# Graph attention over sorted edges, with residual and layer normalisation

A Trainium2 kernel in Tile, and a series of changes to it. Each change is traced through the code, then its result is given.

The kernel runs over 406 batches of up to four 128-edge tiles. Gathers issued by GpSimd fetch K and V rows (in the first 12 batches x rows, which are then projected) into kvrows tiles, TensorE expands Q by one-hot matmuls and projects edge attributes, VectorE forms scores and messages, ScalarE takes the exponential, and one-hot matmuls sum the messages into PSUM windows. In chosen batches the fourth tile is not gathered: its x columns are copied out of `xT_sb` into an xcol tile, multiplied by `wkv_sb` into a colkv tile, and copied into kvrows. The stages of successive batches are interleaved in one Python loop, and `fill()` slips single steps of the Q table (`q_rows`) and of the layernorms of finished windows between them. Tile's slots and semaphores order the engines, and from iteration 12 the loop runs inside `tc.manual_schedule()`.

## The reference

~~~python
import numpy as np
import jax
import jax.numpy as jnp
def _softmax(x, axis=-1):
    return jax.nn.softmax(x, axis=axis)
def _gelu(x):
    return jax.nn.gelu(x, approximate=True)
def _silu(x):
    return jax.nn.silu(x)
def _sigmoid(x):
    return jax.nn.sigmoid(x)
def _layernorm(x, axis=-1, eps=1e-05):
    m = jnp.mean(x, axis=axis, keepdims=True)
    v = jnp.var(x, axis=axis, keepdims=True)
    return (x - m) / jnp.sqrt(v + eps)
def _scatter_add(tgt, idx, src, axis=0):
    return tgt.at[idx].add(src)
def _segment_sum(src, seg, n):
    return jax.ops.segment_sum(src, seg, n)
kernel_name = 'mk_gnn_resnorm_d1_gnn_r8_db2771'
def setup_inputs(seed: int=0):
    np.random.seed(seed)
    _w = jnp.asarray
    def _rec_inputs():
        import jax
        import jax.numpy as jnp
        _gk = jax.random.key(seed)
        x = -0.000202 + 1 * jax.random.normal(jax.random.fold_in(_gk, 1), (6250, 128), jnp.float32)
        _s = jax.random.randint(jax.random.fold_in(_gk, 2), (100000,), 0, 6250, jnp.int32)
        _d = jax.random.randint(jax.random.fold_in(_gk, 3), (100000,), 0, 6250, jnp.int32)
        _loop = jnp.arange(6250, dtype=jnp.int32)
        src = jnp.concatenate([_s, _d, _loop])
        dst = jnp.concatenate([_d, _s, _loop])
        _o = jnp.argsort(dst, stable=True)
        src = src[_o]
        dst = dst[_o]
        edge_attr_128 = -6.47781e-05 + 0.999943 * jax.random.normal(jax.random.fold_in(_gk, 11), (206250, 128), jnp.float32)
        return (x, src, dst, edge_attr_128)
    x, src, dst, edge_attr_128 = _rec_inputs()
    def _L0_gnn_setup():
        import jax, jax.numpy as jnp
        import numpy as np
        N_NODES = 6250
        N_EDGES = 200000
        DIM_H = 128
        N_HEADS = 8
        OUT_DIM = DIM_H // N_HEADS
        key = jax.random.key(seed)
        ks = jax.random.split(key, 7)
        scale = 1.0 / np.sqrt(DIM_H)
        return {'h': jax.random.normal(ks[0], (N_NODES, DIM_H), dtype=jnp.float32), 'edge_attr': jax.random.normal(ks[1], (N_EDGES, DIM_H), dtype=jnp.float32), 'WQ': jax.random.normal(ks[2], (DIM_H, DIM_H), dtype=jnp.float32) * scale, 'WK': jax.random.normal(ks[3], (DIM_H, DIM_H), dtype=jnp.float32) * scale, 'WV': jax.random.normal(ks[4], (DIM_H, DIM_H), dtype=jnp.float32) * scale, 'WE': jax.random.normal(ks[5], (DIM_H, DIM_H), dtype=jnp.float32) * scale, 'edge_index': jax.random.randint(ks[6], (2, N_EDGES), 0, N_NODES, dtype=jnp.int64)}
    _L0_gnn_all = _L0_gnn_setup()
    _L0_gnn_in = {k: v for k, v in _L0_gnn_all.items() if k in ('WQ', 'WK', 'WV', 'WE')}
    del _L0_gnn_all
    return {'x': x, 'src': src, 'dst': dst, 'edge_attr_128': edge_attr_128, 'L0_gnn_WQ': _L0_gnn_in['WQ'], 'L0_gnn_WK': _L0_gnn_in['WK'], 'L0_gnn_WV': _L0_gnn_in['WV'], 'L0_gnn_WE': _L0_gnn_in['WE']}
def reference(x, src, dst, edge_attr_128, L0_gnn_WQ, L0_gnn_WK, L0_gnn_WV, L0_gnn_WE):
    import jax
    import jax.numpy as jnp
    def _L0_gnn_ref(h, edge_attr, WQ, WK, WV, WE, edge_index):
        import jax, jax.numpy as jnp
        import numpy as np
        N_NODES = 6250
        N_EDGES = 200000
        DIM_H = 128
        N_HEADS = 8
        OUT_DIM = DIM_H // N_HEADS
        N = h.shape[0]
        H, D = (N_HEADS, OUT_DIM)
        Qh = (h @ WQ).reshape(N, H, D)
        Kh = (h @ WK).reshape(N, H, D)
        Vh = (h @ WV).reshape(N, H, D)
        Eh = (edge_attr @ WE).reshape(-1, H, D)
        src, dst = (edge_index[0], edge_index[1])
        inv_sqrt_d = 1.0 / np.sqrt(D).astype(np.float32)
        score = jnp.einsum('ehd,ehd,ehd->eh', Kh[src], Qh[dst], Eh) * inv_sqrt_d
        score = jnp.exp(jnp.clip(score, -5.0, 5.0))
        msg = Vh[src] * score[:, :, None]
        wV = jax.ops.segment_sum(msg, dst, num_segments=N)
        Z = jax.ops.segment_sum(score, dst, num_segments=N)
        h_out = wV / (Z[:, :, None] + 1e-06)
        return h_out.reshape(N, H * D)
    edge_index = jnp.stack([src, dst])
    x = _layernorm(x + _L0_gnn_ref(x, edge_attr_128, L0_gnn_WQ, L0_gnn_WK, L0_gnn_WV, L0_gnn_WE, edge_index), axis=-1)
    return x
_drawn_inputs = setup_inputs
def setup_inputs(seed=0):
    import zlib
    import numpy as np
    out = dict(_drawn_inputs(seed))
    spreads = {}
    factors = {}
    for name, (base, spread) in spreads.items():
        noise = np.random.default_rng([zlib.crc32(name.encode()), seed]).standard_normal(out[name].shape)
        drawn = base * np.exp(spread * noise) if base else spread * noise
        out[name] = jnp.asarray(drawn.astype(out[name].dtype))
    for name, factor in factors.items():
        out[name] = (out[name] * factor).astype(out[name].dtype)
    return out
~~~

## The kernel

This version passes the check below.

~~~python
from contextlib import ExitStack
import concourse.bass as bass
import concourse.tile as tile
from concourse import mybir
from concourse.bass import ds
from concourse._compat import with_exitstack
F32 = mybir.dt.float32
I32 = mybir.dt.int32
BF16 = mybir.dt.bfloat16
U8 = mybir.dt.uint8
AF = mybir.ActivationFunctionType
ALU = mybir.AluOpType
AX = mybir.AxisListType
P = 128
N, E, D, H, DH = 6250, 206250, 128, 8, 16
NT = (E + P - 1) // P
EPAD = NT * P
B = 4
G = 4
HW = 64
HALF = 16
DRIFT = 24
LEFT, RIGHT = 43, 128
XC = LEFT + N + RIGHT
MW = D + H
CH = 8
GB = 14
XB = 12
LOCK = XB + 6
STEP = 3
GLEAD = 2
OHB = (3, 5)
TAIL = 8
LAST = NT - TAIL
QL = N // P
HEAD = 132
NG = (NT + G - 1) // G
AHEAD = 2
EB = 6
SLAG = 2
WT = 8
RC = 16
NJ = (NT + WT - 1) // WT
QW = 42
QP = 3
QROWS = QP * QW
QLOOK = 3
QREG = 16
COL0 = 28
COLP = (9, 1)
COLV = (16, 8)
COLL = 14
RING = 4096
SUMS = 8
XT_AT = RING + P
NB = (N + P - 1) // P
def cut_batches():
    out, t = [], 0
    while t < NT:
        k = B
        if t >= NT - TAIL:
            k = 2 if NT - t > 3 else 1
        out.append(range(t, t + k))
        t += k
    return out
def column_tiles():
    batches = cut_batches()
    at = (COL0 + k * COLP[0] // COLP[1] for k in range(len(batches)))
    return [batches[b][-1] for b in at if b < len(batches) and batches[b][-1] < NT - TAIL - 4 * B]
def pair_of(t):
    return (t // (2 * G), t // G % 2) if t < LAST else (NT, 1)
def pair_start(k):
    return (2 * k * G * N + NT // 2) // NT - DRIFT
def window_start(t):
    k, half = pair_of(t)
    return QL * P + HW if k == NT else pair_start(k) + HALF * half
def q_built(j):
    return min(NB, (j * N // NJ + 3 * P - 1) // P)
@with_exitstack
def edge_attention(ctx: ExitStack, tc: tile.TileContext, x, xT, srcT, srcC, dstT, dstB, dst0, bnd, lo, eaT,
                   wq, wkv, we, out, kv, qtab, qs, relD):
    nc = tc.nc
    cp = ctx.enter_context(tc.tile_pool(name="const", bufs=1))
    xT_sb = cp.tile([P, XC], F32, name="xT_sb")
    C0 = min(NT, HEAD)
    src_sb = [cp.tile([P, C0], I32, name="src0"), cp.tile([P, max(1, NT - C0)], I32, name="src1")]
    nc.sync.dma_start(src_sb[0], srcT[:, :C0])
    wkv_sb = cp.tile([D, 2 * D], F32, name="wkv_sb")
    nc.scalar.dma_start(wkv_sb, wkv)
    NX = 6
    cuts = [XC * i // NX for i in range(NX + 1)]
    for a, b in zip(cuts, cuts[1:]):
        nc.sync.dma_start(xT_sb[:, a:b], xT[:, a:b])
    wq_sb = cp.tile([D, D], F32, name="wq_sb")
    we_sb = cp.tile([D, D], F32, name="we_sb")
    nc.scalar.dma_start(we_sb, we)
    nc.scalar.dma_start(wq_sb, wq)
    dst_sb = cp.tile([P, NT], I32, name="dst_sb")
    rel = dst_sb.bitcast(F32)
    ones = cp.tile([P, 1], F32, name="ones")
    nc.vector.memset(ones, 1.0)
    iota_f = cp.tile([P, P], F32, name="iota_f")
    shift = cp.tile([P, 3 * P], F32, name="shift")
    ident = cp.tile([P, P], F32, name="ident")
    halves = [[cp.tile([P, B, P], F32, name=f"onehot{h}{i}") for i in range(OHB[h])] for h in range(2)]
    cnt_i = cp.tile([1, 1], I32, name="cnt_i")
    batches = cut_batches()
    nbat = len(batches)
    col_batches = [t // B for t in column_tiles()]
    col_half = (len(col_batches) + 1) // 2
    col_at = cp.tile([col_half, 2, P], I32, name="col_at")
    def src_col(t):
        return src_sb[0][:, t:t + 1] if t < C0 else src_sb[1][:, t - C0:t - C0 + 1]
    with ExitStack() as fast:
        ip = fast.enter_context(tc.tile_pool(name="init", bufs=1))
        nc.scalar.dma_start(dst_sb[:, :C0], dstT[:, :C0])
        lo_sb = ip.tile([P, NG], I32, name="lo_sb")
        nc.scalar.dma_start(lo_sb, lo)
        io_i = ip.tile([P, 3 * P], I32, name="io_i")
        nc.gpsimd.iota(io_i, pattern=[[1, 3 * P]], base=-P, channel_multiplier=-1)
        io2 = ip.tile([P, P], I32, name="io2")
        nc.gpsimd.iota(io2, pattern=[[1, P]], base=0, channel_multiplier=0)
        nc.vector.tensor_scalar(shift[:HW], io_i[:HW], 0, None, op0=ALU.is_equal)
        nc.vector.tensor_scalar(shift[HW:], io_i[HW:], HALF - HW, None, op0=ALU.is_equal)
        nc.vector.tensor_scalar(ident, io_i[:, P:2 * P], 0, None, op0=ALU.is_equal)
        for h in range(2):
            for tl in halves[h]:
                nc.vector.memset(tl[:, :, HW - HW * h:P - HW * h], 0.0)
        nc.vector.tensor_copy(iota_f, io2)
        dB_sb = [ip.tile([P, WT * P], I32, name="dB_sb", bufs=1)]
        nc.scalar.dma_start(dB_sb[0][:min(P, NJ)], dstB[:min(P, NJ)])
        bnd_c = ip.tile([P, (NJ + P - 1) // P], I32, name="bnd_c")
        nc.scalar.dma_start(bnd_c, bnd[1:].rearrange("o (g p) -> p (o g)", p=P))
        starts = ip.tile([1, NJ], I32, name="starts")
        nc.scalar.dma_start(starts, dst0)
        bnd_r = ip.tile([1, NJ], I32, name="bnd_r")
        nc.scalar.dma_start(bnd_r, bnd[:1, :NJ])
        nc.vector.tensor_tensor(starts, starts, bnd_r, op=ALU.min)
        nc.vector.tensor_scalar(starts, starts, QP, None, op0=ALU.mult)
        third = ip.tile([P, 1], I32, name="third")
        nc.gpsimd.iota(third, pattern=[[0, 1]], base=0, channel_multiplier=21846)
        nc.vector.tensor_scalar(third, third, 16, None, op0=ALU.arith_shift_right)
        node = ip.tile([P, 1], F32, name="node")
        nc.vector.tensor_copy(node, third)
        cn = ip.tile([P, 16], F32, name="cn")
        nc.vector.memset(cn, 0.0)
        counts = []
        def count(rows, cl, vals, hi):
            nc.vector.tensor_scalar(cl, vals, 0.0, float(hi), op0=ALU.max, op1=ALU.min)
            nc.vector.tensor_tensor(cl, cl, vals, op=ALU.is_equal)
            nc.vector.tensor_reduce(cn[:rows, len(counts):len(counts) + 1], cl, axis=AX.X, op=ALU.add)
            counts.append(rows)
        def from_window(i):
            a, k = i * P, min(P, NJ - i * P)
            if i == len(dB_sb):
                dB_sb.append(ip.tile([P, WT * P], I32, name="dB_sb", bufs=1))
                nc.sync.dma_start(dB_sb[i][:k], dstB[a:a + k])
            d = dB_sb[i]
            w = ip.tile([P, 1], F32, name="wq0", bufs=2)
            nc.vector.tensor_tensor(w[:k], d[:k, :1], bnd_c[:k, i:i + 1], op=ALU.min)
            r = ip.tile([P, WT * P], BF16, name="relq", bufs=1)
            nc.vector.tensor_scalar(r[:k], d[:k], w[:k], None, op0=ALU.subtract)
            nc.sync.dma_start(relD[a:a + k], r[:k])
            cl = wp.tile([P, WT * P], F32, name="clq", tag="kvst", bufs=2)
            count(k, cl[:k], r[:k], QW - 1)
        def relative(a, b):
            while a < b:
                g = a // G
                if a % G or b - a < G:
                    e = min(b, (g + 1) * G)
                    nc.vector.tensor_tensor(rel[:, a:e], dst_sb[:, a:e],
                                            lo_sb[:, g:g + 1].to_broadcast([P, e - a]), op=ALU.subtract)
                else:
                    e = b - (b - a) % G
                    k = (e - a) // G
                    nc.vector.tensor_tensor(
                        rel[:, a:e].rearrange("p (g t) -> p g t", t=G),
                        dst_sb[:, a:e].rearrange("p (g t) -> p g t", t=G),
                        lo_sb[:, g:g + k, None].to_broadcast([P, k, G]), op=ALU.subtract)
                a = e
        relative(0, C0)
        def late_loads():
            if NT > C0:
                nc.sync.dma_start(src_sb[1], srcT[:, C0:])
                nc.sync.dma_start(dst_sb[:, C0:], dstT[:, C0:])
        def count_inside():
            W = 4 * 2 * D
            for a in range(0, NT, W):
                e = min(NT, a + W)
                cl = wp.tile([P, W], F32, name="cl", tag="kvst", bufs=2)[:, :e - a]
                count(P, cl, rel[:, a:e], HW - 1)
            nc.vector.tensor_reduce(cn[:, :1], cn, axis=AX.X, op=ALU.add)
            pc = psT.tile([1, 1], F32, name="pc", tag="oT")
            nc.tensor.matmul(pc, cn[:, :1], ones, start=True, stop=True)
            nc.vector.tensor_copy(cnt_i, pc)
        gp = fast.enter_context(tc.tile_pool(name="gather", bufs=GB))
        ep = fast.enter_context(tc.tile_pool(name="edges", bufs=EB))
        wp = fast.enter_context(tc.tile_pool(name="work", bufs=3))
        sp = fast.enter_context(tc.tile_pool(name="sums", bufs=7))
        psE = fast.enter_context(tc.tile_pool(name="psE", bufs=1, space=bass.MemoryType.PSUM))
        psQ = fast.enter_context(tc.tile_pool(name="psQ", bufs=1, space=bass.MemoryType.PSUM))
        psT = fast.enter_context(tc.tile_pool(name="psT", bufs=2, space=bass.MemoryType.PSUM))
        psA = fast.enter_context(tc.tile_pool(name="psA", bufs=2, space=bass.MemoryType.PSUM))
        psX = fast.enter_context(tc.tile_pool(name="psX", bufs=1, space=bass.MemoryType.PSUM))
        iota_p = psX.tile([P, HW], F32, name="iota_p")
        exp_p = psX.tile([P, B, H], F32, name="exp_p")
        nc.vector.tensor_copy(iota_p, iota_f[:, :HW])
        def pair_bank(i, name, shape):
            pool, tag = ((psE, "eps"), (psT, "oT"), (psQ, "qps"), (psT, "oT"))[i % 4]
            return pool.tile(shape, F32, name=name, tag=tag)
        KB = 4
        def table(b0):
            st = wp.tile([P, KB, 2 * D], F32, name="kvst", bufs=2)
            blocks = range(b0, min(NB, b0 + KB))
            for b in blocks:
                n = min(P, N - b * P)
                ps = pair_bank(b, "kvacc", [P, 2 * D])
                made = nc.tensor.matmul(ps[:n], xT_sb[:, LEFT + b * P:LEFT + b * P + n], wkv_sb,
                                        start=True, stop=True)
                if b % 2:
                    nc.vector.tensor_copy(st[:n, b - b0, :], ps[:n])
                else:
                    nc.scalar.copy(st[:n, b - b0, :], ps[:n])
            full = [b for b in blocks if (b + 1) * P <= N]
            if full:
                nc.sync.dma_start(
                    kv[b0 * P:(b0 + len(full)) * P].rearrange("(b p) f -> p b f", p=P),
                    st[:, :len(full), :])
            if len(full) < len(blocks):
                b = blocks[-1]
                nc.sync.dma_start(kv[b * P:N], st[:N - b * P, b - b0, :])
            return made
        manual = []
        xbs, stores, norms, pending, ready, finished, loaded_x = {}, [], [], [], [], [], set()
        built, qwork, loaded, regs, rels = [], [], {}, [], {}
        def q_rows(q):
            n = min(P, N - q * P)
            ps = psT.tile([P, D], F32, name="qrows", tag="oT")
            nc.tensor.matmul(ps[:n], xT_sb[:, LEFT + q * P:LEFT + q * P + n], wq_sb, start=True, stop=True)
            yield ps
            st = wp.tile([P, QP, D], BF16, name="qst", bufs=2)
            r1 = wp.tile([P, D], F32, name="qr1", bufs=2)
            yield nc.vector.tensor_copy(st[:n, 0, :], ps[:n])
            yield nc.vector.tensor_tensor(r1[:n], ps[:n], st[:n, 0, :], op=ALU.subtract)
            yield nc.vector.tensor_copy(st[:n, 1, :], r1[:n])
            yield nc.vector.tensor_tensor(st[:n, 2, :], r1[:n], st[:n, 1, :], op=ALU.subtract)
            nc.sync.dma_start(qs[q * P * QP:(q * P + n) * QP].rearrange("(p s) f -> p s f", s=QP), st[:n])
            built.append(q)
        def build_q(until, now):
            while qwork or (now and len(built) < until):
                if not qwork:
                    qwork.append(q_rows(len(built)))
                if next(qwork[0], None) is None:
                    qwork.pop()
                if not now:
                    break
        def load_q(j):
            if j >= NJ or j in loaded:
                return
            if j % QREG == 0:
                regs[:] = nc.values_load_multi_w_load_instructions(
                    starts[0:1, j:min(NJ, j + QREG)], engines=(mybir.EngineType.SP,),
                    min_val=0, max_val=(N - QW) * QP,
                    skip_runtime_bounds_check_because="starts are bounded by bnd")[1]
            loaded[j] = wp.tile([QROWS, D], BF16, name="qw", bufs=QLOOK + 2)
            nc.sync.dma_start(loaded[j], qs[ds(regs[j % QREG], QROWS), :])
        def load_rel(c):
            if c in rels or c * RC >= NT:
                return
            n = min(RC, NT - c * RC) * P
            rels[c] = wp.tile([QROWS, RC * P], BF16, name="relb", bufs=2)
            nc.sync.dma_start(rels[c][:, :n], relD.rearrange("j e -> (j e)")[None, c * RC * P:c * RC * P + n]
                              .to_broadcast([QROWS, n]))
        chunks, aggs, sums, st8, expanded = {}, {}, {}, {}, {}
        def load_chunk(c):
            if c in chunks or c * CH >= NT:
                return
            n = min(CH, NT - c * CH) * P
            tl = ep.tile([P, CH * P], F32, name="ea")
            nc.sync.dma_start(tl[:, :n], eaT[:, c * CH * P:c * CH * P + n])
            chunks[c] = tl
        def ea_tiles(t, n):
            load_chunk(t // CH)
            j = t % CH * P
            return chunks[t // CH][:, j:j + n * P]
        def lag(b):
            return max(STEP, 12 - (b - LOCK) // 16)
        col_tiles, xT_bytes = {}, xT_sb.bitcast(U8)
        used = [0, 0]
        copied, projected = [0], []
        def columns(b):
            size, runs = COLV
            due = int((b - COL0 + COLL) * runs * COLP[1] / COLP[0] + 1e-6)
            while copied[0] < min(due, len(col_batches) * runs):
                k, j = divmod(copied[0], runs)
                copied[0] += 1
                if k not in col_tiles:
                    col_tiles[k] = wp.tile([P, P], F32, name="xcol", bufs=4)
                to, j = col_tiles[k].bitcast(U8), j * size
                at = nc.values_load_multi_w_load_instructions(
                    col_at[k % col_half:k % col_half + 1, k // col_half, j:j + size], engines=(mybir.EngineType.DVE,),
                    min_val=XT_AT + 4 * LEFT, max_val=XT_AT + 4 * (LEFT + N - 1),
                    skip_runtime_bounds_check_because="edges name nodes")[1]
                for c in range(size):
                    nc.vector.tensor_copy(to[:, 4 * (j + c):4 * (j + c) + 4], xT_bytes[:, ds(at[c] - XT_AT, 4)])
        def project_columns(b):
            if b not in col_batches:
                return
            g = gathered[b]
            k = col_batches.index(b)
            pk = psT.tile([P, 2 * D], F32, name="colkv", tag="oT")
            nc.tensor.matmul(pk, col_tiles.pop(k), wkv_sb, start=True, stop=True)
            projected.append((g, pk))
        def place_columns():
            while projected:
                g, pk = projected.pop()
                nc.vector.tensor_copy(g[:, B - 1, :], pk)
        def gather(b, made=None):
            rows, f = (x, D) if b < XB else (kv, 2 * D)
            g = gp.tile([P, B, 2 * D], F32, name="kvrows")
            for i, t in enumerate(batches[b]):
                if b in col_batches and i == B - 1:
                    continue
                k = min(P, (E - t * P + 63) // 64 * 64)
                if k < P:
                    nc.vector.memset(g[k:, i, :], 0.0)
                ins = nc.gpsimd.indirect_dma_start(
                    out=g[:k, i, :f], out_offset=None, in_=rows,
                    in_offset=bass.IndirectOffsetOnAxis(ap=src_col(t)[:k], axis=0))
                if i == 0 and b >= LOCK:
                    made = expanded[b - lag(b)]
                if i == 0 and made is not None:
                    tc.add_manual_dep(ins.ins, made.ins.name,
                                      mybir.DependencyInfo(mybir.DependencyClass.Sync, mybir.DependencyReason.DATA),
                                      reason="gathers keep to TensorE's pace")
            return g
        def project(g, n):
            pt = psT.tile([P, B, P], F32, name="xtps", tag="oT")
            for i in range(n):
                nc.tensor.transpose(pt[:, i, :], g[:, i, :D], ident)
            xgT = wp.tile([P, B, P], F32, name="xgT", tag="kq", bufs=2)
            nc.scalar.copy(xgT[:, :n], pt[:, :n])
            for i in range(0, n, 2):
                k = min(2, n - i)
                pk = pair_bank(i // 2, "kvps", [P, 2, 2 * D])
                for j in range(k):
                    nc.tensor.matmul(pk[:, j, :], xgT[:, i + j, :], wkv_sb, start=True, stop=True)
                nc.scalar.copy(g[:, i:i + k, :], pk[:, :k, :])
        def stage_0(b):
            t0, n = batches[b][0], len(batches[b])
            half = pair_of(t0)[1]
            oh = halves[half][used[half] % OHB[half]]
            used[half] += 1
            nc.vector.tensor_tensor(oh[:, :n, HW * half:HW * half + HW],
                                    iota_p[:, None, :].to_broadcast([P, n, HW]),
                                    rel[:, t0:t0 + n, None].to_broadcast([P, n, HW]), op=ALU.is_equal)
            st8[b] = oh, None
        def stage_0t(b):
            t0, n = batches[b][0], len(batches[b])
            oh = st8[b][0]
            ohT = wp.tile([QROWS, B * P], BF16, name="onehotT", bufs=AHEAD + 2)
            e0 = t0 % RC * P
            nc.vector.tensor_scalar(ohT[:, :n * P], rels[t0 // RC][:, e0:e0 + n * P], node[:QROWS], None,
                                    op0=ALU.is_equal)
            st8[b] = oh, ohT
        def stage_a(b, g):
            t0, n = batches[b][0], len(batches[b])
            if b < XB:
                project(g, n)
            oh, ohT = st8.pop(b)
            pq = psQ.tile([P, B, D], F32, name="qps")
            for i in range(n):
                expanded[b] = nc.tensor.matmul(pq[:, i, :], ohT[:, i * P:i * P + P], loaded[t0 // WT],
                                               start=True, stop=True)
            pe = psE.tile([P, B, D], F32, name="eps")
            ea = ea_tiles(t0, n)
            for i in range(n):
                nc.tensor.matmul(pe[:, i, :], ea[:, i * P:i * P + P], we_sb, start=True, stop=True)
            st8[b] = [n, g, oh, pq, pe]
        def stage_b(b):
            n, g, oh, pq, pe = st8[b]
            t0 = wp.tile([P, B, D], F32, name="kq", bufs=2)
            nc.vector.tensor_tensor(t0[:, :n], g[:, :n, :D], pq[:, :n], op=ALU.mult)
            yield
            t1 = wp.tile([P, B, D], F32, name="kqe", bufs=2)
            nc.vector.tensor_tensor(t1[:, :n], t0[:, :n], pe[:, :n], op=ALU.mult)
            yield
            sc = wp.tile([P, B, H], F32, name="sc")
            nc.vector.tensor_reduce(sc[:, :n], t1[:, :n].rearrange("p b (h d) -> p b h d", h=H),
                                    axis=AX.X, op=ALU.add)
            yield
            nc.vector.tensor_scalar(sc[:, :n], sc[:, :n], -20.0, 20.0, op0=ALU.max, op1=ALU.min)
            st8[b] = [n, g, oh, sc]
        def weigh(b):
            n, g, oh, sc = st8[b]
            nc.scalar.activation(exp_p[:, :n], sc[:, :n], AF.Exp, scale=0.25)
            m = wp.tile([P, B, MW], F32, name="msg")
            nc.scalar.activation(m[:, :n, D:], sc[:, :n], AF.Exp, scale=0.25)
            st8[b] = [n, g, oh, m]
        def windows(q):
            return [(k, pair_start(k) - q * P) for k in range(min(NT, LAST + 2 * G - 1) // (2 * G))
                    if -HW - HALF < pair_start(k) - q * P < P]
        def add_windows(ps, q, first, stop):
            parts = windows(q)
            for i, (k, s) in enumerate(parts):
                nc.tensor.matmul(ps, shift[:, P - s:2 * P - s], sums[k // 2][:, k % 2],
                                 start=first and i == 0, stop=stop and i == len(parts) - 1)
        def finish(j):
            q = 2 * j
            ps = psT.tile([P, 2, MW], F32, name="finps", tag="oT")
            for i in range(2):
                add_windows(ps[:, i], q + i, True, True)
            fin = sp.tile([P, 2, MW], F32, name="fin", bufs=2)
            nc.scalar.copy(fin, ps)
            pending.append(layernorm(nc, sp, fin, xbs.pop(q), out, q, 2, stores))
        def messages(b):
            n, g, oh, m = st8[b]
            nc.vector.tensor_tensor(
                m[:, :n, :D].rearrange("p b (h d) -> p b h d", h=H),
                g[:, :n, D:].rearrange("p b (h d) -> p b h d", h=H),
                exp_p[:, :n, :, None].to_broadcast([P, n, H, DH]), op=ALU.mult)
        def stage_c(b):
            n, g, oh, m = st8.pop(b)
            for i in range(n):
                t = batches[b][i]
                k, half = pair_of(t)
                q = t * N // NT // P
                if q % 2 == 0 and q < NB and q not in loaded_x:
                    loaded_x.add(q)
                    xbs[q] = load_x(nc, sp, x, q, min(2, NB - q))
                final = k == NT
                u = k if final else k // 2
                first = u not in aggs
                if first:
                    aggs[u] = psA.tile([P, 2, MW], F32, name="agg")
                    if final:
                        add_windows(aggs[u][:, 0], QL, True, False)
                tail = k == NT if t == NT - 1 else pair_of(t + 1)[0] != k
                nc.tensor.matmul(aggs[u][:, 0 if final else k % 2], oh[:, i, :], m[:, i, :],
                                 start=not final and t % (2 * G) == 0, stop=tail)
                if tail and final:
                    norms.extend(pending)
                    pending.clear()
                    while norms:
                        fill()
                    norms.append(layernorm(nc, sp, aggs.pop(u)[:, :1], xbs.pop(QL), out, QL, 1, stores))
                elif tail and (k % 2 == 1 or t == LAST - 1):
                    sums[u] = sp.tile([P, 2, MW], F32, name="sum", bufs=SUMS)
                    nc.scalar.copy(sums[u][:, :k % 2 + 1], aggs.pop(u)[:, :k % 2 + 1])
                    while len(finished) < QL // 2 and all(v // 2 <= u for v, _ in windows(2 * len(finished) + 1)):
                        ready.append(len(finished))
                        finished.append(u)
        gathered = {b: gather(b) for b in range(2)}
        for b0 in range(0, NB, KB):
            made = table(b0)
            if b0 == 2 * KB:
                load_chunk(0)
            for b in range(len(gathered), min(XB, nbat)):
                if (b - 2 if b < 5 else b) * KB > b0:
                    break
                gathered[b] = gather(b, made=made)
        assert len(gathered) == min(XB, nbat)
        from_window(0)
        build_q(q_built(QLOOK + 2), True)
        nc.sync.dma_start(col_at, srcC.rearrange("(h p) e -> p h e", h=2))
        nc.vector.tensor_scalar(col_at, col_at, 4, XT_AT + 4 * LEFT, op0=ALU.mult, op1=ALU.add)
        load_rel(0)
        for j in range(QLOOK):
            load_q(j)
        def fill():
            if qwork:
                build_q(0, False)
            elif norms and next(norms[0], None) is None:
                norms.pop(0)
        held = []
        for b in range(nbat + 3):
            if b >= XB and not manual:
                manual.append(fast.enter_context(tc.manual_schedule()))
            held += [(b + SLAG, store) for store in stores]
            stores.clear()
            if held and (held[0][0] <= b or b >= nbat):
                held.pop(0)[1]()
            if b < nbat:
                load_chunk(batches[b][0] // CH + EB - 3)
                load_rel(batches[b][0] // RC + 1)
                load_q(batches[b][0] // WT + QLOOK)
                g = gathered.pop(b)
                if b == min(XB, nbat - 1):
                    late_loads()
                if b == min(XB + 8, nbat - 1):
                    relative(C0, NT)
                if b == 14:
                    from_window(1)
                if b == 0:
                    for i in range(AHEAD):
                        stage_0(i)
                        stage_0t(i)
                stage_a(b, g)
                if b + GLEAD < nbat and b + GLEAD not in gathered:
                    gathered[b + GLEAD] = gather(b + GLEAD)
            norms.extend(pending)
            pending.clear()
            for j in ready:
                finish(j)
            ready.clear()
            steps = stage_b(b - 1) if 0 <= b - 1 < nbat else iter(())
            next(steps, None)
            if b + AHEAD < nbat:
                stage_0(b + AHEAD)
            fill()
            next(steps, None)
            place_columns()
            if b + AHEAD < nbat:
                stage_0t(b + AHEAD)
            fill()
            next(steps, None)
            if 0 <= b - 2 < nbat:
                messages(b - 2)
            if b < nbat:
                columns(b)
            fill()
            next(steps, None)
            fill()
            if 0 <= b - 1 < nbat:
                weigh(b - 1)
            if 0 <= b - 2 < nbat:
                stage_c(b - 2)
            if b < nbat:
                project_columns(b + GLEAD)
                build_q(q_built(min(NJ - 1, batches[b][0] // WT + QLOOK + 2)), True)
                if not qwork and len(built) < q_built(
                        min(NJ - 1, batches[min(nbat - 1, b + 3)][0] // WT + QLOOK + 2)):
                    qwork.append(q_rows(len(built)))
                    next(qwork[0])
            if b == min(60, nbat):
                count_inside()
            if b == min(80, nbat + 1):
                inside = nc.values_load(cnt_i[0:1, 0:1], min_val=0, max_val=2 * EPAD,
                                        skip_runtime_bounds_check_because="two counts of EPAD edges")
        while norms:
            fill()
        for store in [f for _, f in held] + stores:
            store()
    with tc.If(inside != 2 * E):
        any_order(tc, x, xT_sb, srcT, dstT, eaT, wq_sb, we_sb, iota_f, out, kv, qtab)
@with_exitstack
def any_order(ctx, tc, x, xT_sb, srcT, dstT, eaT, wq_sb, we_sb, iota_f, out, kv, qtab):
    nc = tc.nc
    ap = ctx.enter_context(tc.tile_pool(name="any", bufs=1))
    lp = ctx.enter_context(tc.tile_pool(name="anyl", bufs=2))
    ps1 = ctx.enter_context(tc.tile_pool(name="anyps", bufs=2, space=bass.MemoryType.PSUM))
    for b in range(NB):
        n = min(P, N - b * P)
        ps = ps1.tile([P, D], F32, name="qtps")
        nc.tensor.matmul(ps[:n], xT_sb[:, LEFT + b * P:LEFT + b * P + n], wq_sb, start=True, stop=True)
        st = lp.tile([P, D], F32, name="qts")
        nc.scalar.copy(st[:n], ps[:n])
        nc.sync.dma_start(qtab[b * P:b * P + n], st[:n])
    acc = ap.tile([P, NB, MW], F32, name="acc")
    nc.vector.memset(acc, 0.0)
    with tc.For_i(0, NT, 1) as t:
        ea = lp.tile([P, P], F32, name="aea")
        nc.sync.dma_start(ea, eaT[:, ds(t * P, P)])
        si = lp.tile([P, 1], I32, name="asi")
        nc.sync.dma_start(si, srcT[:, ds(t, 1)])
        di = lp.tile([P, 1], I32, name="adi")
        nc.sync.dma_start(di, dstT[:, ds(t, 1)])
        df = lp.tile([P, 1], F32, name="adf")
        nc.vector.tensor_copy(df, di)
        qi = lp.tile([P, 1], I32, name="aqi")
        nc.vector.tensor_scalar(qi, df, 0.0, None, op0=ALU.max)
        g = lp.tile([P, 2 * D], F32, name="ag")
        nc.gpsimd.indirect_dma_start(out=g[:], out_offset=None, in_=kv,
                                     in_offset=bass.IndirectOffsetOnAxis(ap=si[:, 0:1], axis=0))
        gq = lp.tile([P, D], F32, name="agq")
        nc.gpsimd.indirect_dma_start(out=gq[:], out_offset=None, in_=qtab,
                                     in_offset=bass.IndirectOffsetOnAxis(ap=qi[:, 0:1], axis=0))
        pe = ps1.tile([P, D], F32, name="aeps")
        nc.tensor.matmul(pe, ea, we_sb, start=True, stop=True)
        nc.vector.tensor_tensor(gq, gq, g[:, :D], op=ALU.mult)
        nc.vector.tensor_tensor(gq, gq, pe, op=ALU.mult)
        sc = lp.tile([P, H], F32, name="asc")
        nc.vector.tensor_reduce(sc, gq.rearrange("p (h d) -> p h d", h=H), axis=AX.X, op=ALU.add)
        nc.vector.tensor_scalar(sc, sc, -20.0, 20.0, op0=ALU.max, op1=ALU.min)
        m = lp.tile([P, MW], F32, name="amsg")
        nc.scalar.activation(m[:, D:], sc, AF.Exp, scale=0.25)
        nc.vector.tensor_tensor(m[:, :D].rearrange("p (h d) -> p h d", h=H),
                                g[:, D:].rearrange("p (h d) -> p h d", h=H),
                                m[:, D:, None].to_broadcast([P, H, DH]), op=ALU.mult)
        dq = lp.tile([P, NB], F32, name="adq")
        nc.vector.tensor_scalar(dq, iota_f[:, :NB], -float(P), df, op0=ALU.mult, op1=ALU.add)
        oh = lp.tile([P, NB, P], F32, name="aoh", bufs=1)
        nc.vector.tensor_tensor(oh, iota_f[:, None, :].to_broadcast([P, NB, P]),
                                dq[:, :, None].to_broadcast([P, NB, P]), op=ALU.is_equal)
        for b0 in range(0, NB, 3):
            k = min(3, NB - b0)
            pa = ps1.tile([P, 3, MW], F32, name="aagg")
            for b in range(k):
                nc.tensor.matmul(pa[:, b, :], oh[:, b0 + b, :], m, start=True, stop=True)
            nc.vector.tensor_tensor(acc[:, b0:b0 + k, :], acc[:, b0:b0 + k, :], pa[:, :k, :], op=ALU.add)
    for b in range(NB):
        stores = []
        for _ in layernorm(nc, lp, acc[:, b:b + 1, :], load_x(nc, lp, x, b, 1), out, b, 1, stores):
            pass
        stores[0]()
def load_x(nc, sp, x, q, k):
    n = min(P, N - q * P)
    xb = sp.tile([P, k, D], F32, name="xb", bufs=2)
    nc.sync.dma_start(xb[:n], x[q * P:q * P + (k - 1) * P + n].rearrange("(b p) f -> p b f", p=n))
    return xb
def layernorm(nc, sp, agg, xb, out, q, k, stores):
    n = min(P, N - q * P)
    def new(name, *w):
        return sp.tile([P, k, *w], F32, name=name, bufs=2)
    rz, h, st, mv, v, y, vh, w = (new(*a) for a in (
        ("rz", H), ("h", D), ("st", 6), ("mv", 2), ("v", 1), ("y", 1), ("vh", 1), ("w", 1)))
    vec = nc.vector
    yield vec.tensor_scalar(rz[:n], agg[:n, :, D:], 1e-6, None, op0=ALU.add)
    yield vec.reciprocal(rz[:n], rz[:n])
    yield vec.tensor_tensor(h[:n].rearrange("p b (h d) -> p b h d", h=H),
                            agg[:n, :, :D].rearrange("p b (h d) -> p b h d", h=H),
                            rz[:n, :, :, None].to_broadcast([n, k, H, DH]), op=ALU.mult)
    yield vec.tensor_tensor(h[:n], h[:n], xb[:n], op=ALU.add)
    for i in range(k):
        yield vec.bn_stats(st[:n, i], h[:n, i])
    for i in range(k):
        yield vec.bn_aggr(mv[:n, i], st[:n, i])
    yield vec.tensor_scalar(v[:n], mv[:n, :, 1:2], 1e-5, None, op0=ALU.add)
    yield vec.tensor_scalar(y[:n].bitcast(I32), v[:n].bitcast(I32), -0.5, float(0x5F3759DF),
                            op0=ALU.mult, op1=ALU.add)
    yield vec.tensor_scalar(vh[:n], v[:n], -0.5, None, op0=ALU.mult)
    for _ in range(3):
        yield vec.tensor_tensor(w[:n], y[:n], y[:n], op=ALU.mult)
        yield vec.tensor_tensor(w[:n], w[:n], vh[:n], op=ALU.mult)
        yield vec.scalar_tensor_tensor(y[:n], w[:n], 1.5, y[:n], op0=ALU.add, op1=ALU.mult)
    for i in range(k):
        yield vec.tensor_scalar(h[:n, i], h[:n, i], mv[:n, i, 0:1], y[:n, i], op0=ALU.subtract, op1=ALU.mult)
    stores.append(lambda: nc.sync.dma_start(
        out[q * P:q * P + (k - 1) * P + n].rearrange("(b p) f -> p b f", p=n), h[:n]))
def kernel(x, src, dst, edge_attr_128, L0_gnn_WQ, L0_gnn_WK, L0_gnn_WV, L0_gnn_WE):
    import numpy as np
    import concourse.bacc as bacc
    from concourse.bass_utils import run_bass_kernel_spmd
    x = np.ascontiguousarray(x)
    src, dst, ea = np.asarray(src), np.asarray(dst), np.asarray(edge_attr_128)
    xT = np.zeros((D, XC), x.dtype)
    xT[:, LEFT:LEFT + N] = x.T
    srcT = np.zeros(EPAD, src.dtype)
    srcT[:E] = src
    dstT = np.full(EPAD, -1, dst.dtype)
    dstT[:E] = dst
    eaT = np.zeros((D, EPAD), ea.dtype)
    eaT[:, :E] = ea.T
    arrays = {
        "x": x,
        "xT": xT,
        "srcT": np.ascontiguousarray(srcT.reshape(NT, P).T),
        "srcC": np.ascontiguousarray(srcT.reshape(NT, P)[(column_tiles() + [0])[:(len(column_tiles()) + 1) // 2 * 2]]),
        "dstT": np.ascontiguousarray(dstT.reshape(NT, P).T),
        "dstB": np.concatenate([dstT, np.full(NJ * WT * P - EPAD, -1, dst.dtype)]).reshape(NJ, WT * P),
        "dst0": np.ascontiguousarray(dstT[None, ::WT * P]),
        "bnd": np.broadcast_to(
            np.array([min(N, P * q_built(j)) - QW for j in range((NJ + P - 1) // P * P)], np.int32),
            (2, (NJ + P - 1) // P * P)).copy(),
        "lo": np.ascontiguousarray(np.broadcast_to(
            np.array([window_start(g * G) for g in range(NG)], np.int32), (P, NG))),
        "eaT": eaT,
        "wq": np.ascontiguousarray(L0_gnn_WQ),
        "wkv": np.ascontiguousarray(np.concatenate([np.asarray(L0_gnn_WK), np.asarray(L0_gnn_WV)], 1)),
        "we": np.ascontiguousarray(L0_gnn_WE),
    }
    nc = bacc.Bacc("TRN2", target_bir_lowering=False, num_devices=1, dynamic_dma_scratch_size=RING)
    args = {k: nc.dram_tensor(k, a.shape, mybir.dt.from_np(a.dtype), kind="ExternalInput").ap()
            for k, a in arrays.items()}
    args["out"] = nc.dram_tensor("out", (N, D), F32, kind="ExternalOutput").ap()
    args["kv"] = nc.dram_tensor("kv", (N, 2 * D), F32, kind="Internal").ap()
    args["qs"] = nc.dram_tensor("qs", (N * QP, D), BF16, kind="Internal").ap()
    args["relD"] = nc.dram_tensor("relD", (NJ, WT * P), BF16, kind="Internal").ap()
    args["qtab"] = nc.dram_tensor("qtab", (N, D), F32, kind="Internal").ap()
    with tile.TileContext(nc) as tc:
        edge_attention(tc, **args)
    r = run_bass_kernel_spmd(nc, [arrays], core_ids=[0])
    return r.results[0]["out"]
~~~

## The check

Each version is built for the chip and then run in the instruction-level simulator with its race detector on. The run must end, and the outputs must be finite and agree with the reference within bounds. A version can fail by a data race (a PSUM bank conflict among them), a semaphore race, a deadlock, NaN or inf, wrong values, a read of memory that it has not written, or a refusal by the build. The simulator fills memory that was never written with NaN and refuses most reads of bytes that still belong to an earlier tile. Tile gives a tile its slot at its first write; tiles of one tag take their slots in the order in which the code first writes them, while other ready work may be reordered; a deadlock over slots is found when the kernel is built.

## Change 1, to the kernel above

~~~diff
--- before.py
+++ after.py
@@ -46,10 +46,11 @@
 QROWS = QP * QW
 QLOOK = 3
 QREG = 16
-COL0 = 28
-COLP = (9, 1)
-COLV = (16, 8)
-COLL = 14
+COL0 = 32
+COLP = (13, 5)
+COLA = (8, 13)
+COLV = (8, 3)
+COLL = 8
 RING = 4096
 SUMS = 8
 XT_AT = RING + P
@@ -231,7 +232,7 @@
                 nc.sync.dma_start(kv[b * P:N], st[:N - b * P, b - b0, :])
             return made
         manual = []
-        xbs, stores, norms, pending, ready, finished, loaded_x = {}, [], [], [], [], [], set()
+        xbs, stores, norms, pending, waiting, ready, finished, loaded_x = {}, [], [], [], [], [], [], set()
         built, qwork, loaded, regs, rels = [], [], {}, [], {}
         def q_rows(q):
             n = min(P, N - q * P)
@@ -284,25 +285,28 @@
             j = t % CH * P
             return chunks[t // CH][:, j:j + n * P]
         def lag(b):
-            return max(STEP, 12 - (b - LOCK) // 16)
+            return max(STEP, 12 - (b - LOCK) // 40)
         col_tiles, xT_bytes = {}, xT_sb.bitcast(U8)
         used = [0, 0]
-        copied, projected = [0], []
-        def columns(b):
-            size, runs = COLV
-            due = int((b - COL0 + COLL) * runs * COLP[1] / COLP[0] + 1e-6)
-            while copied[0] < min(due, len(col_batches) * runs):
-                k, j = divmod(copied[0], runs)
-                copied[0] += 1
+        copied, projected = {}, []
+        def columns(eng, b, share=1.0):
+            size, runs = COLA if eng is nc.scalar else COLV
+            first = 0 if eng is nc.scalar else COLA[0] * COLA[1]
+            engine = mybir.EngineType.Activation if eng is nc.scalar else mybir.EngineType.DVE
+            copy = eng.copy if eng is nc.scalar else eng.tensor_copy
+            due = int((b - COL0 + COLL - 1 + share) * runs * COLP[1] / COLP[0] + 1e-6)
+            while copied.get(engine, 0) < min(due, len(col_batches) * runs):
+                k, j = divmod(copied.get(engine, 0), runs)
+                copied[engine] = copied.get(engine, 0) + 1
                 if k not in col_tiles:
                     col_tiles[k] = wp.tile([P, P], F32, name="xcol", bufs=4)
-                to, j = col_tiles[k].bitcast(U8), j * size
+                to, j = col_tiles[k].bitcast(U8), first + j * size
                 at = nc.values_load_multi_w_load_instructions(
-                    col_at[k % col_half:k % col_half + 1, k // col_half, j:j + size], engines=(mybir.EngineType.DVE,),
+                    col_at[k % col_half:k % col_half + 1, k // col_half, j:j + size], engines=(engine,),
                     min_val=XT_AT + 4 * LEFT, max_val=XT_AT + 4 * (LEFT + N - 1),
                     skip_runtime_bounds_check_because="edges name nodes")[1]
                 for c in range(size):
-                    nc.vector.tensor_copy(to[:, 4 * (j + c):4 * (j + c) + 4], xT_bytes[:, ds(at[c] - XT_AT, 4)])
+                    copy(to[:, 4 * (j + c):4 * (j + c) + 4], xT_bytes[:, ds(at[c] - XT_AT, 4)])
         def project_columns(b):
             if b not in col_batches:
                 return
@@ -439,7 +443,8 @@
                 nc.tensor.matmul(aggs[u][:, 0 if final else k % 2], oh[:, i, :], m[:, i, :],
                                  start=not final and t % (2 * G) == 0, stop=tail)
                 if tail and final:
-                    norms.extend(pending)
+                    norms.extend(waiting + pending)
+                    waiting.clear()
                     pending.clear()
                     while norms:
                         fill()
@@ -467,13 +472,15 @@
         load_rel(0)
         for j in range(QLOOK):
             load_q(j)
+        qborn, now = [0], [0]
         def fill():
-            if qwork:
+            if qwork and qborn[0] < now[0]:
                 build_q(0, False)
             elif norms and next(norms[0], None) is None:
                 norms.pop(0)
         held = []
         for b in range(nbat + 3):
+            now[0] = b
             if b >= XB and not manual:
                 manual.append(fast.enter_context(tc.manual_schedule()))
             held += [(b + SLAG, store) for store in stores]
@@ -498,7 +505,9 @@
                 stage_a(b, g)
                 if b + GLEAD < nbat and b + GLEAD not in gathered:
                     gathered[b + GLEAD] = gather(b + GLEAD)
-            norms.extend(pending)
+                columns(nc.scalar, b, 0.5)
+            norms.extend(waiting)
+            waiting[:] = pending
             pending.clear()
             for j in ready:
                 finish(j)
@@ -509,15 +518,15 @@
                 stage_0(b + AHEAD)
             fill()
             next(steps, None)
-            place_columns()
             if b + AHEAD < nbat:
                 stage_0t(b + AHEAD)
             fill()
             next(steps, None)
             if 0 <= b - 2 < nbat:
                 messages(b - 2)
+            place_columns()
             if b < nbat:
-                columns(b)
+                columns(nc.vector, b)
             fill()
             next(steps, None)
             fill()
~~~

The change splits the xcol copies between ScalarE and VectorE, respaces the column batches, starts each layernorm one iteration later through `waiting`, gates `fill` and moves `place_columns()` after `messages`. Two things are to be checked: whether both engines have written all 128 columns of each xcol tile before `project_columns` multiplies it, and whether colkv leaves its `oT` slot before a later first write needs that slot.

`COLA = (8, 13)` gives ScalarE columns 0 to 103, and `COLV = (8, 3)` starts VectorE at `first` = 104, which makes 128. Column batch k is c = 32 + m with m = 13k // 5, and its matmul is issued at the end of iteration c − 2. ScalarE's `due` there is int((5.5 + m) · 5) = 27 + 5m; since 5m ≥ 13k − 4, it reaches 13k + 23 against 13k + 13 runs. VectorE's is int((6 + m) · 15/13) ≥ 3k + 6 against 3k + 3. Both calls precede the matmul, so every column is written. The lead never exceeds 30/13 tiles, so three xcol tiles fit `bufs=4`.

From iteration 12 on, only colkv and one qrows can hold the two `oT` slots at the end of an iteration; finps is the only third claimant, apart from one `pc` in iteration 60, when no colkv is held. In iteration 38, colkv of batch 39 and `q_rows(8)` hold both when `finish(1)` issues finps. Of TensorE and ScalarE, VectorE's work up to `place_columns()` needs only matmuls and `weigh` calls issued before that finps. Its second `fill()` issues the last read of qrows, and `place_columns()` follows `messages`. Both slots return without finps.

Verdict: it passes the check.

Result: the version passed the check.

## Change 2, to the kernel above

~~~diff
--- before.py
+++ after.py
@@ -509,7 +509,6 @@
                 stage_0(b + AHEAD)
             fill()
             next(steps, None)
-            place_columns()
             if b + AHEAD < nbat:
                 stage_0t(b + AHEAD)
             fill()
~~~

The change deletes the call of `place_columns()` from the main loop and leaves `project_columns` and `projected` as they were. Two things are to be checked: whether `g[:, B - 1, :]` of every batch in `col_batches` is written before `stage_b` and `messages` read it, and whether each colkv tile gives its `oT` slot back to the tiles that follow it.

`gather` skips `i == B - 1` when `b in col_batches`, so for batch 28, the first of them, three gathers fill blocks 0 to 2 of `g`. Block 3 has one other writer, `nc.vector.tensor_copy(g[:, B - 1, :], pk)` in `place_columns`, because `project` runs only for `b < XB` = 12. With the call gone, `projected` only collects pairs. The pool has `GB = 14` buffers and this is the twenty-ninth kvrows tile, so block 3 of its slot still belongs to an earlier kvrows tile.

In iteration 29 `stage_b(28)` begins with `nc.vector.tensor_tensor(t0[:, :n], g[:, :n, :D], pq[:, :n], op=ALU.mult)` and n = 4. That reads block 3, bytes this tile never wrote, and the simulator refuses it. A chip would multiply in the K rows of other edges, and `messages` would use their V rows.

Each colkv now has a single accessor, its matmul. Tile's release depends on all accessors, so the `oT` slot returns when the matmul ends. The build completes, and the run stops at the kvrows read.

Verdict: it reads memory that it has not written, or goes out of bounds.

Result: the version read memory that it had not written, or went out of bounds.

~~~text
RuntimeError: Attempt to read data for sbuf tensor kvrows_2341 (id: 300) accessed memory that's potentially conflicting with
  - kvrows_1179 (line 320, id: 175)
~~~

## Change 3, to the kernel above

~~~diff
--- before.py
+++ after.py
@@ -362,7 +362,7 @@
             e0 = t0 % RC * P
             nc.vector.tensor_scalar(ohT[:, :n * P], rels[t0 // RC][:, e0:e0 + n * P], node[:QROWS], None,
                                     op0=ALU.is_equal)
-            st8[b] = oh, ohT
+            st8[b] = st8[b][0], ohT
         def stage_a(b, g):
             t0, n = batches[b][0], len(batches[b])
             if b < XB:
@@ -382,10 +382,10 @@
             t0 = wp.tile([P, B, D], F32, name="kq", bufs=2)
             nc.vector.tensor_tensor(t0[:, :n], g[:, :n, :D], pq[:, :n], op=ALU.mult)
             yield
-            t1 = wp.tile([P, B, D], F32, name="kqe", bufs=2)
+            t1 = t0
             nc.vector.tensor_tensor(t1[:, :n], t0[:, :n], pe[:, :n], op=ALU.mult)
             yield
-            sc = wp.tile([P, B, H], F32, name="sc")
+            sc = wp.tile([P, B, H], F32, name="sc", bufs=2)
             nc.vector.tensor_reduce(sc[:, :n], t1[:, :n].rearrange("p b (h d) -> p b h d", h=H),
                                     axis=AX.X, op=ALU.add)
             yield
@@ -394,7 +394,7 @@
         def weigh(b):
             n, g, oh, sc = st8[b]
             nc.scalar.activation(exp_p[:, :n], sc[:, :n], AF.Exp, scale=0.25)
-            m = wp.tile([P, B, MW], F32, name="msg")
+            m = wp.tile([P, B, MW], F32, name="msg", bufs=2)
             nc.scalar.activation(m[:, :n, D:], sc[:, :n], AF.Exp, scale=0.25)
             st8[b] = [n, g, oh, m]
         def windows(q):
~~~

The change multiplies by `pe` in place in the kq tile instead of a kqe tile, cuts sc and msg to two buffers each, and rereads the one-hot from `st8[b]`. Two things are to be checked: whether two msg slots cover every tile live between `weigh` and `stage_c`, and whether the two kq slots, shared with xgT, stay free of overlap until the `tensor_reduce` has read them.

Iteration b calls `messages(b - 2)`, `weigh(b - 1)` and `stage_c(b - 2)` in that order. When `weigh(b - 1)` first writes its msg tile, the tile of b − 2 still awaits the matmuls of `stage_c`. The tile of b − 3 had its last read issued in iteration b − 1. Two tiles are live, and there are two slots. The sc tile is written by `stage_b(b - 1)` and read by `weigh(b - 1)` in the same iteration, so two slots hold it as well.

With `t1 = t0` the product goes to the addresses of its own fp32 input, element by element, and the `tensor_reduce` follows as the next step of the same iteration. For b from 1 to 10 the kq tag is first written in the order xgT(b), kq(b − 1), xgT(b + 1), kq(b). The third write can take the slot of xgT(b), whose matmuls `stage_a(b)` issued. The fourth can then take the slot of kq(b − 1), whose `tensor_reduce` was issued in iteration b. From 12 on only kq remains, each slot returning after two iterations. `st8[b][0]` is the same `oh` object.

Verdict: it passes the check.

Result: the version passed the check.

## Change 4, on top of change 1

~~~diff
--- before.py
+++ after.py
@@ -29,7 +29,7 @@
 LOCK = XB + 6
 STEP = 3
 GLEAD = 2
-OHB = (3, 5)
+OHB = 5
 TAIL = 8
 LAST = NT - TAIL
 QL = N // P
@@ -47,9 +47,9 @@
 QLOOK = 3
 QREG = 16
 COL0 = 32
-COLP = (13, 5)
-COLA = (8, 13)
-COLV = (8, 3)
+COLP = (5, 2)
+COLA = (8, 12)
+COLV = (8, 4)
 COLL = 8
 RING = 4096
 SUMS = 8
@@ -103,7 +103,7 @@
     iota_f = cp.tile([P, P], F32, name="iota_f")
     shift = cp.tile([P, 3 * P], F32, name="shift")
     ident = cp.tile([P, P], F32, name="ident")
-    halves = [[cp.tile([P, B, P], F32, name=f"onehot{h}{i}") for i in range(OHB[h])] for h in range(2)]
+    onehots = [cp.tile([P, HW + 2 * B * P], F32, name=f"onehot{i}") for i in range(OHB)]
     cnt_i = cp.tile([1, 1], I32, name="cnt_i")
     batches = cut_batches()
     nbat = len(batches)
@@ -124,9 +124,9 @@
         nc.vector.tensor_scalar(shift[:HW], io_i[:HW], 0, None, op0=ALU.is_equal)
         nc.vector.tensor_scalar(shift[HW:], io_i[HW:], HALF - HW, None, op0=ALU.is_equal)
         nc.vector.tensor_scalar(ident, io_i[:, P:2 * P], 0, None, op0=ALU.is_equal)
-        for h in range(2):
-            for tl in halves[h]:
-                nc.vector.memset(tl[:, :, HW - HW * h:P - HW * h], 0.0)
+        for tl in onehots:
+            nc.vector.memset(tl[:, :HW], 0.0)
+            nc.vector.memset(tl[:, HW:].rearrange("p (t n) -> p t n", n=P)[:, :, HW:], 0.0)
         nc.vector.tensor_copy(iota_f, io2)
         dB_sb = [ip.tile([P, WT * P], I32, name="dB_sb", bufs=1)]
         nc.scalar.dma_start(dB_sb[0][:min(P, NJ)], dstB[:min(P, NJ)])
@@ -287,7 +287,7 @@
         def lag(b):
             return max(STEP, 12 - (b - LOCK) // 40)
         col_tiles, xT_bytes = {}, xT_sb.bitcast(U8)
-        used = [0, 0]
+        used = [0]
         copied, projected = {}, []
         def columns(eng, b, share=1.0):
             size, runs = COLA if eng is nc.scalar else COLV
@@ -350,23 +350,37 @@
                 for j in range(k):
                     nc.tensor.matmul(pk[:, j, :], xgT[:, i + j, :], wkv_sb, start=True, stop=True)
                 nc.scalar.copy(g[:, i:i + k, :], pk[:, :k, :])
+        def together(b):
+            t0 = batches[b][0]
+            n = len(batches[b])
+            if n == B and b + 1 < nbat and len(batches[b + 1]) == B and t0 % (2 * B) == 0:
+                return [b, b + 1]
+            return [] if n == B and t0 % (2 * B) else [b]
         def stage_0(b):
-            t0, n = batches[b][0], len(batches[b])
-            half = pair_of(t0)[1]
-            oh = halves[half][used[half] % OHB[half]]
-            used[half] += 1
-            nc.vector.tensor_tensor(oh[:, :n, HW * half:HW * half + HW],
+            group = together(b)
+            if not group:
+                return
+            t0, n = batches[b][0], sum(len(batches[i]) for i in group)
+            tl = onehots[used[0] % OHB]
+            used[0] += 1
+            nc.vector.tensor_tensor(tl[:, HW:].rearrange("p (t n) -> p t n", n=P)[:, :n, :HW],
                                     iota_p[:, None, :].to_broadcast([P, n, HW]),
                                     rel[:, t0:t0 + n, None].to_broadcast([P, n, HW]), op=ALU.is_equal)
-            st8[b] = oh, None
+            for i in group:
+                st8[i] = tl, HW + (batches[i][0] - t0) * P - HW * pair_of(batches[i][0])[1], None
         def stage_0t(b):
-            t0, n = batches[b][0], len(batches[b])
-            oh = st8[b][0]
-            ohT = wp.tile([QROWS, B * P], BF16, name="onehotT", bufs=AHEAD + 2)
+            group = together(b)
+            if not group:
+                return
+            t0, n = batches[b][0], sum(len(batches[i]) for i in group)
+            ohT = wp.tile([QROWS, 2 * B * P], BF16, name="onehotT", bufs=3)
             e0 = t0 % RC * P
             nc.vector.tensor_scalar(ohT[:, :n * P], rels[t0 // RC][:, e0:e0 + n * P], node[:QROWS], None,
                                     op0=ALU.is_equal)
-            st8[b] = oh, ohT
+            for i in group:
+                tl, at, _ = st8[i]
+                k = (batches[i][0] - t0) * P
+                st8[i] = (tl, at), ohT[:, k:k + len(batches[i]) * P]
         def stage_a(b, g):
             t0, n = batches[b][0], len(batches[b])
             if b < XB:
@@ -440,7 +454,7 @@
                     if final:
                         add_windows(aggs[u][:, 0], QL, True, False)
                 tail = k == NT if t == NT - 1 else pair_of(t + 1)[0] != k
-                nc.tensor.matmul(aggs[u][:, 0 if final else k % 2], oh[:, i, :], m[:, i, :],
+                nc.tensor.matmul(aggs[u][:, 0 if final else k % 2], oh[0][:, oh[1] + i * P:oh[1] + i * P + P], m[:, i, :],
                                  start=not final and t % (2 * G) == 0, stop=tail)
                 if tail and final:
                     norms.extend(waiting + pending)
~~~

The change builds one-hots for two batches at once in five shared padded tiles, cuts onehotT to three double-width buffers, and respaces and resplits the column copies. Two things are to be checked: whether each 128-column window from `oh[1]` holds its batch's 64 one-hot columns and zeros elsewhere, and whether the `onehots` and onehotT rotations spare tiles still to be read, the single-batch tail included.

Each tile of `onehots` has 64 zero columns, then eight blocks of 64 one-hot and 64 zero columns; `stage_0` writes only the one-hot parts. Groups start at `t0 % 8 == 0`, so the first batch has half 0 and offset 64, and its windows read one-hot, then zeros. The second has half 1 and offset 64 + 512 − 64 = 512, where a zero part precedes block 4. Batch 400 stands alone at offset 64. Tail batches have half 1 and offset 0, which starts in the zero pad. Every window matches its half.

A pair built in iteration b is last read by `stage_c(b + 3)` in b + 5, and its tile is rewritten in b + 10. In the tail, iteration 402 rewrites the tile of batches 398 and 399, last read in 401; iteration 403 rewrites that of 400, last read in 402. onehotT is read by `stage_a` up to b + 3; two are live, under three slots.

The column split is 96 + 32 = 128. At projection ScalarE has at least 12k + 24 runs against 12k + 12, VectorE at least 4k + 8 against 4k + 4.

Verdict: it passes the check.

Result: the version passed the check.

## Change 5, to the kernel above

~~~diff
--- before.py
+++ after.py
@@ -197,16 +197,16 @@
         ep = fast.enter_context(tc.tile_pool(name="edges", bufs=EB))
         wp = fast.enter_context(tc.tile_pool(name="work", bufs=3))
         sp = fast.enter_context(tc.tile_pool(name="sums", bufs=7))
-        psE = fast.enter_context(tc.tile_pool(name="psE", bufs=1, space=bass.MemoryType.PSUM))
-        psQ = fast.enter_context(tc.tile_pool(name="psQ", bufs=1, space=bass.MemoryType.PSUM))
-        psT = fast.enter_context(tc.tile_pool(name="psT", bufs=2, space=bass.MemoryType.PSUM))
-        psA = fast.enter_context(tc.tile_pool(name="psA", bufs=2, space=bass.MemoryType.PSUM))
+        psE = fast.enter_context(tc.tile_pool(name="psE", bufs=2, space=bass.MemoryType.PSUM))
+        psQ = fast.enter_context(tc.tile_pool(name="psQ", bufs=2, space=bass.MemoryType.PSUM))
+        psT = fast.enter_context(tc.tile_pool(name="psT", bufs=1, space=bass.MemoryType.PSUM))
+        psA = fast.enter_context(tc.tile_pool(name="psA", bufs=1, space=bass.MemoryType.PSUM))
         psX = fast.enter_context(tc.tile_pool(name="psX", bufs=1, space=bass.MemoryType.PSUM))
         iota_p = psX.tile([P, HW], F32, name="iota_p")
         exp_p = psX.tile([P, B, H], F32, name="exp_p")
         nc.vector.tensor_copy(iota_p, iota_f[:, :HW])
         def pair_bank(i, name, shape):
-            pool, tag = ((psE, "eps"), (psT, "oT"), (psQ, "qps"), (psT, "oT"))[i % 4]
+            pool, tag = ((psE, "eps"), (psT, "oT"), (psQ, "qps"))[i % 3]
             return pool.tile(shape, F32, name=name, tag=tag)
         KB = 4
         def table(b0):
~~~

The change gives psE and psQ two PSUM buffers each, leaves psT and psA one each, and rotates `pair_bank` over three tags. Two things are to be checked: whether every `oT` tile, with qrows, colkv and finps among them, has its last read issued before the next one's first write, and whether each agg tile is copied out before the next group's first matmul needs its slot.

`col_batches` is 28, 37, 46 and so on, so iteration 71 ends with `project_columns(73)`, and colkv takes the only `oT` slot. Its sole reader is `place_columns()` in iteration 72. Still in 71, `q_built(40)` = 12 blocks exist and the look-ahead asks for `q_built(42)` = 13. So `q_rows(12)` is started, and its matmul needs an `oT` slot for qrows.

In iteration 72 the first `fill()` finds `qwork` and issues `nc.vector.tensor_copy(st[:n, 0, :], ps[:n])`; `place_columns()` comes after it. Under `tc.manual_schedule()` VectorE keeps the written order, and the Trainium skill's page "PSUM — Partial Sum Buffer" calls its queue strict FIFO. The circle closes: the qrows matmul waits for the slot, the slot waits for the colkv copy, the colkv copy waits behind the qrows copy, and that copy waits for the qrows matmul.

Agg u is copied by ScalarE in the `stage_c` of iteration 4u + 5 and the next agg's first matmul comes in 4u + 6 (402 and 403 for the short agg 100), so psA holds with one buffer. The `oT` circle stops the build.

Verdict: it deadlocks.

Result: the version deadlocked.

~~~text
DeadlockException: Deadlock detected!
Tile qrows_6605 (needed by I-6606, InstMatmult from kernel.py::239) is waiting for a slot of tag 'oT' of pool 'psT' (bufs=1); all of that tag's slots are held by colkv_6603.
If the tiles on a line above must be live at the same time, raise bufs= for their tag or give some of them another tag.
  line 680, in kernel: with tile.TileContext(nc) as tc:
~~~

## Change 6, on top of change 1

~~~diff
--- before.py
+++ after.py
@@ -443,8 +443,7 @@
                 nc.tensor.matmul(aggs[u][:, 0 if final else k % 2], oh[:, i, :], m[:, i, :],
                                  start=not final and t % (2 * G) == 0, stop=tail)
                 if tail and final:
-                    norms.extend(waiting + pending)
-                    waiting.clear()
+                    norms.extend(pending)
                     pending.clear()
                     while norms:
                         fill()
@@ -532,15 +531,18 @@
             fill()
             if 0 <= b - 1 < nbat:
                 weigh(b - 1)
+            if b < nbat:
+                columns(nc.scalar, b)
             if 0 <= b - 2 < nbat:
                 stage_c(b - 2)
             if b < nbat:
                 project_columns(b + GLEAD)
                 build_q(q_built(min(NJ - 1, batches[b][0] // WT + QLOOK + 2)), True)
                 if not qwork and len(built) < q_built(
-                        min(NJ - 1, batches[min(nbat - 1, b + 3)][0] // WT + QLOOK + 2)):
+                        min(NJ - 1, batches[min(nbat - 1, b + 4)][0] // WT + QLOOK + 2)):
                     qwork.append(q_rows(len(built)))
                     next(qwork[0])
+                    qborn[0] = b + 1
             if b == min(60, nbat):
                 count_inside()
             if b == min(80, nbat + 1):
~~~

The change adds a second ScalarE `columns` call after `weigh`, starts q_rows one batch earlier with a `qborn` mark that delays `fill`, and leaves `waiting` out of the final drain. Two things are to be checked: whether two `oT` slots suffice while qrows is held beside colkv and finps, and whether every layernorm still in `waiting` at the final tile runs and is stored.

The look-ahead index is now (b + 4) // 2 + 5, which rises on even b, so a q_rows starts at the end of an even iteration. `qborn[0] = b + 1` equals `now[0]` in the next iteration, so `fill` leaves it alone. `build_q(..., True)` at the end of b + 1 loops `while qwork` and reads qrows out. An agg u ends in `stage_c(4u + 3)`, iteration 4u + 5, so finps is issued in 4u + 6, an even iteration, when no qrows is held. Column batches are at least two apart and each colkv is read in the next iteration, so one is live. The pairs are qrows with colkv or finps with colkv: two slots. The one `pc`, in iteration 60, meets neither qrows nor colkv. The second ScalarE call raises `due` to int((b − 24) · 5), a lead of 30/13 tiles, within `bufs=4`.

The last pair's highest window is k = 198, in agg 99, so `finish(23)` runs in iteration 402. Its layernorm enters `waiting` in 403 and `norms` in 404. Tile 1611 reaches `stage_c` in 407 with `waiting` empty. `while norms:` drains the rest, and the closing loop issues the remaining stores.

Verdict: it passes the check.

Result: the version passed the check.

## Change 7, on top of change 6

~~~diff
--- before.py
+++ after.py
@@ -443,7 +443,8 @@
                 nc.tensor.matmul(aggs[u][:, 0 if final else k % 2], oh[:, i, :], m[:, i, :],
                                  start=not final and t % (2 * G) == 0, stop=tail)
                 if tail and final:
-                    norms.extend(pending)
+                    norms.extend(waiting + pending)
+                    waiting.clear()
                     pending.clear()
                     while norms:
                         fill()
@@ -479,7 +480,6 @@
                 norms.pop(0)
         held = []
         for b in range(nbat + 3):
-            now[0] = b
             if b >= XB and not manual:
                 manual.append(fast.enter_context(tc.manual_schedule()))
             held += [(b + SLAG, store) for store in stores]
@@ -504,9 +504,7 @@
                 stage_a(b, g)
                 if b + GLEAD < nbat and b + GLEAD not in gathered:
                     gathered[b + GLEAD] = gather(b + GLEAD)
-                columns(nc.scalar, b, 0.5)
-            norms.extend(waiting)
-            waiting[:] = pending
+            norms.extend(pending)
             pending.clear()
             for j in ready:
                 finish(j)
~~~

The change drops the `now[0] = b` update and the earlier ScalarE `columns` call, and moves `pending` straight into `norms`, draining `waiting` at the final tile. Two things are to be checked: whether every q_rows that is started finishes and reaches `qs` before `load_q` reads its rows, and whether the remaining `columns` calls fill each xcol tile before `project_columns` reads it.

`now` stays `[0]`, so `qborn[0] < now[0]` is false in every iteration and `fill` passes `qwork` by. The call `build_q(..., True)` at the end of each iteration loops `while qwork`, so a q_rows begun at the end of b issues its copies and its `qs` store at the end of b + 1. For j ≥ 4 `load_q(j)` is first issued in iteration 2j − 6. The end of iteration 2j − 7 has already forced q_built(j + 1) blocks. `bnd` keeps the 42-row window below P · q_built(j). Windows 0 to 3 rest on the `q_built(5)` = 4 blocks built before the loop. Every row is stored in the program ahead of its load, and Tile orders the two.

`columns(nc.scalar, b)` stands after `weigh` and before `project_columns(b + GLEAD)`. For batch c = 32 + m, m = 13k // 5, its `due` in iteration c − 2 is 30 + 5m ≥ 13k + 26, against 13k + 13. VectorE reaches at least 3k + 6 against 3k + 3. Thus 104 + 24 columns are written; at most three xcol tiles are open, under four.

Verdict: it passes the check.

Result: the version passed the check.
